# A change to a kernel

A Trainium2 kernel in raw Bass. Each change is traced through the code before it is run; then its result is given, and at the end why.

## The inputs

From the reference program:

~~~python
kernel_name = 'mk_decoder_postln_d2_seqx_r4_3dfd7f'
~~~

The reference program's inputs, by name, type and shape:

~~~text
x: float32 [4, 512, 512]
ctx_2048: float32 [4, 512, 512]
L0_attn_W_in: float32 [512, 1536]
L0_attn_b_in: float32 [1536]
L0_attn_W_out: float32 [512, 512]
L0_attn_b_out: float32 [512]
L0_attn_gamma: float32 [512]
L0_attn_beta: float32 [512]
L0_ffn_gate_w: float32 [512, 64]
L0_ffn_gate_proj_w: float32 [64, 512, 192]
L0_ffn_up_proj_w: float32 [64, 512, 192]
L0_ffn_down_proj_w: float32 [64, 192, 512]
L1_attn_w_qkv: float32 [1536, 512]
L1_attn_b_qkv: float32 [1536]
L1_attn_w_out: float32 [512, 512]
L1_attn_b_out: float32 [512]
L1_xattn_w: float32 [512]
L1_xattn_u: float32 [512]
L1_ffn_gate_weight: float32 [128, 512]
L1_ffn_gate_up_proj: float32 [48, 384, 512]
L1_ffn_down_proj: float32 [48, 512, 192]
L1_ffn_old_to_new: int32 [128]
~~~

## The kernel

This version passes the check below. Parts that the changes do not touch are left out, as marked.

~~~python
from contextlib import ExitStack
import concourse.bass as bass
from concourse import mybir
ALU = mybir.AluOpType
ACT = mybir.ActivationFunctionType
AX = mybir.AxisListType
F32 = mybir.dt.float32
F32R = mybir.dt.float32r
BF16 = mybir.dt.bfloat16
I32 = mybir.dt.int32
U32 = mybir.dt.uint32
P = 128
B, S, D = 4, 512, 512
# ... lines 14 to 51 left out
    def wait(self, n=None):
# ... lines 53 to 78 left out
        self.nc, self.asked, self.there, self.before = nc, asked, there, before
# ... lines 80 to 931 left out
def experts(nc, d, s, which):
# ... lines 933 to 938 left out
    with ctx:
# ... lines 940 to 993 left out
        s_g = s["gathered"][which]
# ... lines 995 to 1048 left out
        def _(pool):
# ... lines 1050 to 1057 left out
            def gather(t):
                nc.gpsimd.indirect_dma_start(
                    out=xg[:, t % G, :], out_offset=None, in_=x,
                    in_offset=bass.IndirectOffsetOnAxis(ap=ids[:, t:t + 1].bitcast(U32), axis=0),
                    bounds_check=TOK + 15, oob_is_err=False).then_inc(s_g[t % G], 16)
# ... lines 1063 to 1085 left out
            for q in range(G):
                pool.wait_ge(s_g[q], n_steps * 16 + (32 if q < LEAD - G else 16))
# ... lines 1088 to 1243 left out
        def _(pe):
# ... lines 1245 to 1278 left out
            def transpose_x(q, g):
                pe.wait_ge(s_g[q], g * 16 + 16)
# ... lines 1281 to 1295 left out
            def down(t, q, r):
                pe.wait_ge(s_hTl, t + 1)
                pe.wait_ge(s_dl, r * 2 + 2)
                pe.wait_ge(s_ye, t + 1)
                n = r % NB
                upper, lower, rest = (w[:, bass.ds(n, 1), :].rearrange("p a n -> p (a n)") for w in (wd_h, wd_l, wd_r))
                nc.tensor.matmul(yp[:, q, :], hT_h[:, q, 0:P], upper, start=True, stop=False)
                nc.tensor.matmul(yp[:, q, :], hT_l[:, q, 0:P], upper, start=False, stop=False)
                nc.tensor.matmul(yp[:, q, :], hT_h[:, q, 0:P], lower, start=False, stop=False)
                nc.tensor.matmul(yp[:, q, :], hT_h[:, q, P:2 * P], rest, start=False, stop=False)
                nc.tensor.matmul(yp[:, q, :], hT_l[:, q, P:2 * P], rest, start=False, stop=True).then_inc(s_y, 1)
            r, _ = ranks(pe, 0, 1)
            transpose_x(0, 0)
            transpose_x(1, 0)
            gate_up(0, 0, r[0])
            transpose_x(2, 0)
            gate_up(1, 1, r[1])
            transpose_h(0, 0)
            with pe.Fori(0, steps) as g:
                with pe.If(g < n_steps):
                    r, _ = ranks(pe, g * G, G + 1)
                    for q in range(G):
                        transpose_x((q + 3) % G, g + (q + 3) // G)
                        gate_up(g * G + q + 2, q % 2, r[q + 2])
                        transpose_h(g * G + q + 1, (q + 1) % 2)
                        down(g * G + q, q % 2, r[q])
def kept_experts(nc, d, s):
    x, acc = d["x5"], (d["acc1"], d["odd1"])
    wgu_d, wd_d = d["wgu1"], d["wd1"]
    ctx = ExitStack()
    with ctx:
        sb, ps, sem = alloc(nc, ctx)
        wgu = sb("wgu_sbk", [P, NF, KC, 2 * INTER])
        wd = sb("wd_sbk", [P, NF, 2, D])
        wgu_h = sb("wgu_hk", [P, NF, KC, 2 * INTER], F32R)
        wgu_l = sb("wgu_lk", [P, NF, KC, 2 * INTER], F32R)
        wd_h = sb("wd_hk", [P, NF, D], F32R)
        wd_l = sb("wd_lk", [P, NF, D], F32R)
        wd_r = sb("wd_rk", [P, NF, D], F32R)
        xg = sb("xgk", [P, GK, D])
        xT_h = sb("xgT_hk", [P, 2, KC, CAP], F32R)
        xT_l = sb("xgT_lk", [P, 2, KC, CAP], F32R)
        sg = sb("sgk", [P, 2, 2, CAP])
        h = sb("hk", [P, 2, 2, CAP])
        h_h = sb("h_hk", [P, 2, 2, CAP], F32R)
        h_l = sb("h_lk", [P, 2, 2, CAP], F32R)
        ysb = sb("ysbk", [P, G, D])
        ids, wts = s["ids"], s["wts"]
        tpx = ps("tpxk", [P, 2, 512])
        gu = ps("guk", [P, 2, 2, 512])
        yp = ps("ypk", [P, 2, 512])
        s_clear = sem("rows_cleared")
        s_wt = [sem(f"expert_loaded{n}") for n in range(2)]
        s_wh = sem("expert_upper")
        s_gl = sem("gate_up_lower")
        s_dl = sem("down_lower")
        s_g = s["gathered"][1]
        s_add = s["added"][1]
        s_xT = sem("x_transposed")
        s_xTh = sem("xT_upper")
        s_xTl = sem("xT_lower")
        s_gu = sem("gate_up_product")
        s_sg = sem("silu_ready")
        s_h = sem("h_ready")
        s_hh = sem("h_upper")
        s_hl = sem("h_lower")
        s_y = sem("down_product")
        s_ye = sem("y_taken")
        block = ctx.enter_context(nc.Block(no_gpsimd_drain=True))
        rounds = T1 // ROUND
        def rows(t):
            return IR if t % 2 else P
        def in_rounds(eng, step):
            step(0, True, False)
            with eng.Fori(1, rounds - 1) as g:
                step(g, False, False)
            step(rounds - 1, False, True)
        @block.sync
        def _(sp):
            for e in range(E1):
# ... lines 1376 to 1381 stand in the diff
                sp.dma_start(wgu[:, n, :, :], wgu_d[e * P:(e + 1) * P, :, :]).then_inc(s_wt[e % 2], 16)
                sp.dma_start(wd[:, n, 0, :], wd_d[e * INTER:e * INTER + P, :]).then_inc(s_wt[e % 2], 16)
                sp.dma_start(wd[0:IR, n, 1, :], wd_d[e * INTER + P:(e + 1) * INTER, :]).then_inc(s_wt[e % 2], 16)
        @block.gpsimd
        def _(pool):
            def gather(t):
                if t >= GK:
                    pool.wait_ge(s_xT, t - GK + 1)
                elif t % 2 == 0:
                    pool.wait_ge(s_clear, t // 2 + 1)
                nc.gpsimd.indirect_dma_start(
                    out=xg[0:rows(t), t % GK, :], out_offset=None, in_=x,
                    in_offset=bass.IndirectOffsetOnAxis(ap=ids[0:rows(t), t:t + 1].bitcast(U32), axis=0),
                    bounds_check=TOK + 15, oob_is_err=False).then_inc(s_g[t // 2 % NF], 16)
            def scatter_add(t):
                if t >= 2:
                    pool.wait_ge(s_add[t % 2], (t // 2) * 16)
                pool.wait_ge(s_ye, t + 3)
                nc.gpsimd.indirect_dma_start(
                    out=acc[t % 2], out_offset=bass.IndirectOffsetOnAxis(ap=ids[0:rows(t), t:t + 1].bitcast(U32), axis=0),
                    in_=ysb[0:rows(t), t % G, :], in_offset=None, bounds_check=TOK + 15, oob_is_err=False,
                    compute_op=ALU.add).then_inc(s_add[t % 2], 16)
            for t in range(GK):
                gather(t)
            for t in range(GK, AHEADK):
                gather(t)
            for t in range(T1):
                scatter_add(t)
                if t + AHEADK < T1:
                    gather(t + AHEADK)
            for n in range(2):
                pool.wait_ge(s_add[n], T1 // 2 * 16)
        @block.scalar
        def _(act):
            act.sem_inc(s_ye, 2)
            def gate_up_upper(g, n, reused):
                act.wait_ge(s_wt[n % 2], (g * (NF // 2) + n // 2) * 48 + 48)
                if reused:
                    act.wait_ge(s_gu, g * ROUND + (2 * n + 2 - ROUND))
                nc.scalar.copy(wgu_h[:, n, :, :], wgu[:, n, :, :]).then_inc(s_wh, 1)
            def down_upper(g, n, reused):
                act.wait_ge(s_wt[n % 2], (g * (NF // 2) + n // 2) * 48 + 48)
                if reused:
                    act.wait_ge(s_y, g * ROUND + (2 * n + 3 - ROUND))
                nc.scalar.copy(wd_h[:, n, :], wd[:, n, 0, :]).then_inc(s_wh, 1)
                nc.scalar.copy(wd_r[0:IR, n, :], wd[0:IR, n, 1, :]).then_inc(s_wh, 1)
            def copy_xT(g, n):
                act.wait_ge(s_xT, g * ROUND + 2 * n + 1)
                nc.scalar.copy(xT_h[:, n % 2, :, 0:P], tpx[:, 0, :].rearrange("p (k m) -> p k m", m=P)).then_inc(s_xTh, 1)
                act.wait_ge(s_xT, g * ROUND + 2 * n + 2)
                nc.scalar.copy(xT_h[:, n % 2, :, P:CAP],
                               tpx[:, 1, :].rearrange("p (k m) -> p k m", m=P)[:, :, 0:IR]).then_inc(s_xTh, 1)
            def silu(g, n):
                act.wait_ge(s_gu, g * ROUND + 2 * n + 1)
                nc.scalar.activation(sg[:, n % 2, 0, :], gu[:, n % 2, 0, 0:CAP], ACT.Silu).then_inc(s_sg, 1)
                act.wait_ge(s_gu, g * ROUND + 2 * n + 2)
                nc.scalar.activation(sg[IR:P, n % 2, 1, :], gu[0:IR, n % 2, 1, 0:CAP], ACT.Silu).then_inc(s_sg, 1)
            def h_upper(g, n):
                act.wait_ge(s_h, g * ROUND + 2 * n + 1)
                nc.scalar.copy(h_h[:, n % 2, 0, :], h[:, n % 2, 0, :]).then_inc(s_hh, 1)
            def rest_upper(g, n):
                act.wait_ge(s_h, g * ROUND + 2 * n + 2)
                nc.scalar.copy(h_h[IR:P, n % 2, 1, :], h[IR:P, n % 2, 1, :]).then_inc(s_hh, 1)
            def weighted(g, q, reused):
                act.wait_ge(s_y, g * ROUND + q + 2)
                if reused:
                    act.wait_ge(s_add[q % 2], g * (8 * ROUND) + (q // 2) * 16 - 16)
                m = IR if q % 2 else P
                nc.scalar.activation(ysb[0:m, q % G, :], yp[0:m, q % 2, :], ACT.Copy,
                                     scale=wts[0:m, bass.ds(g * ROUND + q, 1)]).then_inc(s_ye, 1)
            def step(g, first, last):
                for n in range(NF):
                    if not (last and n + 2 >= NF):
                        copy_xT(g + (n + 2) // NF, (n + 2) % NF)
                    if not (last and n + 3 >= NF):
                        gate_up_upper(g + (n + 3) // NF, (n + 3) % NF, not first or n + 3 >= NF)
                        down_upper(g + (n + 3) // NF, (n + 3) % NF, not first or n + 3 >= NF)
                    if not (last and n + 1 >= NF):
                        silu(g + (n + 1) // NF, (n + 1) % NF)
                        h_upper(g + (n + 1) // NF, (n + 1) % NF)
# ... lines 1462 to 1526 left out
        def _(pe):
            pe.sem_inc(s_y, 1)
            ident = s["ident"]
            def transpose_x(g, n, taken):
                pe.wait_ge(s_g[n], g * 32 + 32)
# ... lines 1532 to 2527 left out
        s.update(ids=sb("idsk", [P, T1], I32), wts=sb("wtsk", [P, T1]))
# ... lines 2529 to 2585 left out
~~~

## The check

Each version is built for the chip and then run in the instruction-level simulator with its race detector on. The run must end, and the outputs must be finite and agree with the reference within bounds. A version can fail by a data race, a semaphore race, a deadlock, NaN or inf, wrong values, a read of memory that it has not written, or a refusal by the build. The simulator fills memory that was never written with NaN and refuses most reads of bytes that still belong to an earlier tile.

## Change 1, to the kernel above

~~~diff
--- before.py
+++ after.py
@@ -1376,6 +1376,9 @@
                 n = e % NF
                 if e >= 2:
                     sp.wait_ge(s_wt[e % 2], e // 2 * 48)
+                if e == 2:
+                    for n in range(2):
+                        sp.wait_ge(s_g[n], 32)
                 if e >= NF:
                     sp.wait_ge(s_gl, e - NF + 1)
                     sp.wait_ge(s_dl, (e - NF) * 2 + 2)
~~~

### Trace

1. The diff has one hunk, in the kept experts' `sync` block. Between the `e >= 2` wait and the `e >= NF` waits, a branch taken only at `e == 2` waits for 32 on `s_g[0]` and on `s_g[1]`. The branch's loop variable is called `n`, a name already in use. The lines after it index `wgu[:, n, :, :]`, `wd[:, n, 0, :]` and `wd[0:IR, n, 1, :]` and increment `s_wt[e % 2]`. No buffer, bank or shape is declared or resized.

2. Can the new waits be met? `gather(t)` increments `s_g[t // 2 % NF]` by 16, so t = 0, 1 bring `s_g[0]` to 32 and t = 2, 3 bring `s_g[1]` to 32. For t below `GK` the gather waits only on `s_clear`, whose incrementer is left out. At t >= `GK` it waits on `s_xT`. The value of `GK` is in the omitted lines. If `GK` is at least 4, these four gathers need no expert weights and no cycle is printed.

3. Can the wait for 32 be met by a wrong mix of increments? For `s_g[0]`, the next users are t = 2·NF and 2·NF + 1. PE's `transpose_x` waits `g * 32 + 32` on the same semaphore, and a gather past `GK` waits on `s_xT`. With GK = 2·NF the later gather follows the transpose, which already saw 32. The size of `GK` is not printed, so this stays conditional; nothing visible makes it a fault.

4. What is `n` after the inserted loop? The body sets `n = e % NF` at its top. Python does not scope a `for` variable, so `for n in range(2)` leaves `n = 1`. `NF` is left out, but `g * (NF // 2) + n // 2` and the alternation of `s_wt` indicate an even ring, and separate tests for `e >= 2` and `e >= NF` suggest 4. With NF = 4, `n` should be 2 at e = 2; with NF = 2 it should be 0. Neither is 1. No later line restores it before the loads.

5. First trips with NF = 4. At e = 0, three DMAs go to slot 0 and `s_wt[0]` rises to 48. At e = 1, three DMAs go to slot 1 and `s_wt[1]` rises to 48. At e = 2, SP waits for `s_wt[0]` at 48, then for both gather counts, then issues three DMAs into slot 1, incrementing `s_wt[0]` to 96. At e = 3, `n = 3`, after `s_wt[1]` at 48. At e = 4, `n = 0` again. A middle trip such as e = 6 uses slot 2 and the last trip uses its own residue, so only expert 2 is misdirected.

6. Are expert 1's writes to slot 1 finished before expert 2's writes to the same bytes? The wait at e = 2 is on `s_wt[0]`, which expert 1 does not increment. The gathers come from the Pool queue and depend on `ids` and `x`, with no printed wait on `s_wt[1]`. Both transfer sets are issued by SP, but the Trainium skill's DMA page states that completion is not FIFO per issuing engine and that only the full completion count shows data has landed. The write pair is unordered.

7. Are ACT's reads of slot 1 ordered with those writes? `gate_up_upper(0, 1, ...)` waits for `s_wt[1]` at 48 and copies `wgu[:, 1, :, :]`; `down_upper` copies `wd[:, 1, 0, :]` and `wd[0:IR, 1, 1, :]`. The `s_gl` and `s_dl` waits that protect slot reuse run only for `e >= NF`, so not at e = 2 with four slots. Nothing holds SP's expert 2 loads until those ACT copies complete. A second unordered pair follows, a read against a DMA write.

8. What does slot 2 hold? `gate_up_upper(0, 2, ...)` waits for `s_wt[0]` at 96, which the misdirected loads satisfy, then reads `wgu[:, 2, :, :]`. No DMA has written that slot before e = 6, so this would be a read of unwritten memory. That read comes behind expert 2's completion, therefore after the conflicting writes of steps 6 and 7.

9. Ranking: the extra waits look harmless, but the reused name sends expert 2 into slot 1. The earliest fault is the overlap of slot 1 writes with expert 1's loads and ACT's copies, independent of timing because no semaphore orders them. The unwritten read of slot 2 comes later, and wrong or NaN results would come behind it. The forecast is a failure reported as a data race, with the unwritten read as the next candidate.

Verdict before the run: it fails with a data race (chance of passing: 2 in 100).

### Result

The version failed with a data race.

~~~text
RaceCondition: Single-core race (core 0)
WRITE(wgu_sbk) without proper synchronization with prior op WRITE(wgu_sbk) that updates expert_loaded1 to 16, but this WRITE only waited on expert_loaded1 >= 0. Both are SDMA packets (numbered per (queue, engine) ring, over the whole run, in the order their producers registered them): prior is packets on HWDGE queue of SP (qSPDynamicHW) engines 0,1,2,3,4,5,6,7,8,9,10,11,12,13,14,15 (#265 on engine 0); current is packets on HWDGE queue of SP (qSPDynamicHW) engines 0,1,2,3,4,5,6,7,8,9,10,11,12,13,14,15 (#268 on engine 0): same ring (engine 0), but no packet from #265 up to (not including) #268 c [cut]
Prior Instruction I-10456 :  SP DMACopy out=[dt.float32@wgu_sbk_set+1536:[[6144, 128], [1, 1536]]] in=[dt.float32@in_wgu1_set+196608:[[1536, 128], [1, 1536]]] queue=qSPDynamicHW mode=Copy oob_is_err=True cce_op=AluOpType.bypass single_packet=False ant_dge_precooked=True  update:S[expert_loaded1]+=16
Current Instruction I-10462 :  SP DMACopy wait:S[rows_gathered1_1]>=32 out=[dt.float32@wgu_sbk_set+1536:[[6144, 128], [1, 1536]]] in=[dt.float32@in_wgu1_set+393216:[[1536, 128], [1, 1536]]] queue=qSPDynamicHW mode=Copy oob_is_err=True cce_op=AluOpType.bypass single_packet=False ant_dge_precooked=True  update:S[expert_loaded0]+=16
~~~

## Trying a fix

Steps 4 to 6 found this fault: the inserted `for n in range(2)` leaves `n` at 1, so expert 2's load I-10462 writes `wgu_sbk` at offset 1536, the slot of expert 1's I-10456, having waited on `expert_loaded1` only for 0. Renaming the inserted loop's variable restores slot 2 and keeps both waits.

~~~diff
--- before.py
+++ after.py
@@ -1378,6 +1378,6 @@
                     sp.wait_ge(s_wt[e % 2], e // 2 * 48)
                 if e == 2:
-                    for n in range(2):
-                        sp.wait_ge(s_g[n], 32)
+                    for q in range(2):
+                        sp.wait_ge(s_g[q], 32)
                 if e >= NF:
                     sp.wait_ge(s_gl, e - NF + 1)
~~~

With `n` left at `e % NF`, expert 2 goes to its own slot, which ACT reads after `s_wt[0]` reaches 96, so both overlaps and the unwritten read vanish. The two waits stay. Their risk is a cycle: gathers 0 to 3 must not need expert 2's weights. That holds if `GK` is at least 4, which is likely, and if the left-out clearing of the rows needs no weights. Chance of passing: 92 in 100.

The patched version passed the check.

The run confirms that the rename removes the reported race and that both gather waits can be met; it was not run on a chip. The patch cures the fault and gives up no part of the change: expert 2's loads still wait for gathers 0 to 3. The forecast's `GK` of at least 4 and its view of the row clearing are guesses at left-out lines, and the pass prints neither.

## Why change 1 failed

The Trainium skill's DMA page decides the case: sharing a queue or engine does not order the writes of two DMAs, so here a wait that shows the first one complete is needed, such as one on its completion semaphore. Before the change, `n = e % NF` gave neighbouring experts different slots, and the `s_gl` and `s_dl` waits guard reuse from `e >= NF`. A chip would be harmed too (not run): even in order, the writes leave expert 2's weights in slot 1 while slot 2 lacks them.

The trace in hindsight. Steps 4 and 6 decide the case and hold. Step 4 inferred NF = 4 because its value is left out; the message's strides, 6144 for a row and 1536 for a slot, settle it. Step 2 left `GK` and the incrementer of `s_clear` open, and the pass of the patched version shows that the added waits can be met. The mix of increments considered in step 3 was not reported in that run either. Steps 7 and 8 named ACT's reads of slot 1 and the unwritten slot 2; the message names neither, so no run showed them. The patched version has neither, since its expert 2 loads go to slot 2.

To carry over. When a loop is inserted into generator code between the assignment of an index and its uses, check whether its variable reuses that name, and recompute the slot written after it. If two DMAs then write one slot, look for a wait on the first one's completion semaphore, since a shared queue does not order their writes.
